# A change to a kernel

A Trainium2 kernel in raw Bass. Each change is traced through the code before it is run; then its result is given, and at the end why.

## The inputs

From the reference program:

~~~python
kernel_name = 'mk_adaln_d1_jaxref_r8_e971c3'
~~~

The reference program's inputs, by name, type and shape:

~~~text
L0_attn_x: float32 [1, 2048, 256]
L0_attn_w_qa: float32 [256, 96]
L0_attn_q_a_norm_w: float32 [96]
L0_attn_w_qb: float32 [96, 3072]
L0_attn_w_kva: float32 [256, 128]
L0_attn_kv_a_norm_w: float32 [64]
L0_attn_w_kvb: float32 [64, 4096]
L0_attn_w_o: float32 [2048, 256]
L0_ffn_w_gate: float32 [256, 8]
L0_ffn_wi_0: float32 [8, 256, 128]
L0_ffn_wi_1: float32 [8, 256, 128]
L0_ffn_wo: float32 [8, 128, 256]
L0_c: float32 [1, 256]
L0_wmod: float32 [256, 1536]
~~~

## The kernel

This version passes the check below. Parts that the changes do not touch are left out, as marked.

~~~python
import math
from contextlib import ExitStack
import numpy as np
import concourse.bass as bass
import concourse.mybir as mybir
F32 = mybir.dt.float32
F32R = mybir.dt.float32r
BF16 = mybir.dt.bfloat16
F16 = mybir.dt.float16
U32 = mybir.dt.uint32
ACT = mybir.ActivationFunctionType
ALU = mybir.AluOpType
AXX = mybir.AxisListType.X
P = 128
S, D = 2048, 256
H, QL, KVL = 16, 96, 64
DN, DR, DV = 128, 64, 128
E, M = 8, 128
NT = S // P
NP = H // 2
KD = D // P
BT = 4
NB = NT // BT
BW = BT * P
SCALE = 1.0 / math.sqrt(DN + DR)
LN_EPS, RMS_EPS = 1e-5, 1e-6
# ... lines 27 to 32 left out
FIRST = []
# ... lines 34 to 37 left out
NC = len(CHUNKS)
FIRST.append(NC)
S_RING, P_RING, PT_RING, MX_RING = 5, 8, 5, 8
# ... lines 41 to 65 left out
    turn, at = divmod(s - FIRST[1], NC)
# ... lines 67 to 81 left out
def adaln_block_kernel(nc, x, w_qa, q_norm, w_qb, w_kva, kv_norm, w_kvb, w_o, w_gate, wi_0, wi_1, wo, c, wmod,
                       cos_t, sin_t, cos_k, sin_k, out):
    stack = ExitStack()
    def sb(scope, name, shape, dt=F32):
        return scope.enter_context(nc.sbuf_tensor(name, shape, dt))
    def sem(name):
        return stack.enter_context(nc.semaphore(name))
    with stack:
        bank = [stack.enter_context(nc.psum_tensor(f"bank{n}", [P, BW], F32)) for n in range(8)]
        lat = sb(stack, "lat", [P, NT, H * KVL])
        w_vo = sb(stack, "w_vo", [P, NP, D])
        rowsum = sb(stack, "rowsum", [P, NT, H + 2, 4])
        ident = sb(stack, "ident", [P, P])
        gates = sb(stack, "gates", [P, 2, D])
        modc = sb(stack, "modc", [P, 4, KD])
        neg_half = sb(stack, "neg_half", [P, 2 * BT])
        turnstile = sb(stack, "turnstile", [P, 1])
# ... lines 99 to 110 left out
        wq_dram = nc.dram_tensor("wq_parts", (2, NP + 1, QL, 3 * P), F32, kind="Internal").ap()
# ... lines 112 to 115 left out
def prepare(nc, sb, sem, k):
    bank, lat, ident, modc, gates, neg_half = k["bank"], k["lat"], k["ident"], k["modc"], k["gates"], k["neg_half"]
    turnstile = k["turnstile"]
    w_vo, wq_dram, values, ident16, mask16 = k["w_vo"], k["wq_dram"], k["values"], k["ident16"], k["mask16"]
    kt = [(k["kt_a_hi"], k["kt_a_lo"]), (k["kt_b_hi"], k["kt_b_lo"]), (k["ql_hi"], k["ql_lo"])]
    with ExitStack() as own:
        flat = lat[:, :, :].rearrange("p t n -> p (t n)")
# ... lines 123 to 130 left out
        xs = sb(own, "xs", [P, NT, D])
# ... lines 132 to 142 left out
        stats = sb(own, "stats", [P, BT, 6])
        mv = sb(own, "mv", [P, BT, 2])
        rstd = sb(own, "rstd", [P, BT])
# ... lines 146 to 151 left out
        xn = xn_place[:, 0:BT * D].rearrange("p (t n) -> p t n", t=BT)
        qn = xn_place[:, BT * D:BT * (D + QL)].rearrange("p (t n) -> p t n", t=BT)
        ht = ht_place.rearrange("p (k n) -> p k n", k=KD)
# ... lines 155 to 178 left out
        for at, hd in ((KVL, 0), (P, 1)):
            moves += [(at, 0, even[:, :, hd], 1.0), (at, 1, odd[:, :, hd], 1.0)]
        for at, hd in ((2 * P, 1), (2 * P + DR, 0)):
# ... lines 182 to 190 left out
        with nc.Block() as block:
# ... lines 192 to 359 left out
            def _(pe):
# ... lines 361 to 388 left out
                for g in range(2):
                    for j in range(8):
                        last = pe.matmul(bank[g][0:QL, j * KVL:j * KVL + KVL], wqb_t[:, 8 * g + j, :], wk_t[:, 8 * g + j, :],
# ... lines 392 to 394 left out
                for n in range(NP // 2):
                    for j in range(4):
                        h = 4 * n + j
                        last = pe.matmul(bank[2 + n][(h % 2) * KVL:(h % 2) * KVL + KVL, (j // 2) * D:(j // 2) * D + D],
# ... lines 399 to 403 left out
                with pe.Fori(0, NB) as b:
                    pe.wait_ge(xn_ok, b * BT + BT)
                    for kd in range(KD):
                        for t in range(BT):
                            last = pe.transpose(bank[kd][:, t * P:t * P + P], xn[:, t, kd * P:kd * P + P], ident[:, :])
                        last.then_inc(xt_mm, 1)
                    pe.wait_ge(ht_ok, b * KD + KD)
                    for t in range(BT):
                        for kd in range(KD):
                            last = pe.matmul(bank[2 + t][:, 0:QL + KVL + DR], ht[:, kd, t * P:t * P + P], wa[:, kd, :],
# ... lines 414 to 416 left out
                    for n, at in enumerate((0, KVL)):
                        for t in range(BT):
                            last = pe.transpose(bank[6 + n][:, t * P:t * P + P], kk[:, t, at:at + P], ident[:, :])
                        last.then_inc(kk_mm, 1)
                    for t in range(BT):
                        last = pe.transpose(bank[0][0:QL, t * P:t * P + P], qn[:, t, :], ident[:, :])
                    last.then_inc(kk_mm, 1)
def attend(nc, sb, sem, k):
    bank, lat, rowsum, ident, wq_dram, values = k["bank"], k["lat"], k["rowsum"], k["ident"], k["wq_dram"], k["values"]
# ... lines 426 to 430 left out
    with ExitStack() as own:
        wq = [sb(own, f"wq_pair_{p}", [QL, 3 * P], F32R) for p in ("hi", "lo")]
# ... lines 433 to 465 left out
        def query_products(pe, g, part, use):
            w = [wq[p][:, part * P:part * P + P] for p in range(2)]
            x = [ql[p][:, g].rearrange("p t n -> p (t n)") for p in range(2)]
            for n, (a, b) in enumerate(((0, 0), (0, 1), (1, 0))):
                last = pe.matmul(bank_of(use)[:, :], w[a], x[b], start=(n == 0), stop=(n == 2))
            last.then_inc(use_done, 1)
        ROT, PLAIN = (slice(DR, P), slice(0, DR)), (slice(0, DR), slice(DR, P))
        def query_cosine(dve, g, part, use):
            at = slice(g * BW, g * BW + BW)
# ... lines 475 to 482 left out
        def query_sum(dve, hd):
            dve.tensor_tensor(out=qf[ROT[hd], hd, :], in0=qf[ROT[hd], hd, :], in1=qs[ROT[hd], :], op=ALU.add).then_inc(q_sum, 1)
        def query_high(act, g, hd, n):
            act.wait_ge(q_sum, n * 2 + (hd + 1))
            act.activation(q_hi[:, g % 2, hd, :], qf[:, hd, :], ACT.Copy).then_inc(q_hi_ok, 1)
        def query_low(pool, g, hd, n):
            pool.wait_ge(q_hi_ok, n * 2 + (hd + 1))
            pool.tensor_tensor(out=q_lo[:, g % 2, hd, :], in0=qf[:, hd, :], in1=q_hi[:, g % 2, hd, :].bitcast(F32),
                               op=ALU.subtract).then_inc(q_lo_ok, 1)
        with nc.Block() as block:
            @block.sync
            def _(sp):
                for part in range(2):
                    sp.dma_start(wq[part][:, :].bitcast(F32), wq_dram[part, 0]).then_inc(wq_in, 16)
                with sp.Fori(0, NP) as hp:
                    sp.wait_ge(use_done, hp * NU + (BASE_USES + USE["q", NG - 2, 2] + 1))
                    for part in range(2):
                        sp.dma_start(wq[part][:, :].bitcast(F32),
                                     wq_dram[part, bass.ds(hp + 1, 1)].rearrange("g p n -> (g p) n")).then_inc(wq_in, 16)
                sp.wait_ge(wq_in, 32 * (NP + 1))
            @block.gpsimd
            def _(pool):
                pool.memset(rowsum[:, :, :, :], 0.0).then_inc(zeroed, 1)
                for hd in range(2):
                    query_low(pool, 0, hd, 0)
                def low_parts(hp, s):
# ... lines 509 to 511 left out
                    pool.tensor_tensor(out=pt_lo[:, s % PT_RING, 0:n], in0=full, in1=cut(full),
                                       op=ALU.subtract).then_inc(low_ok["p"], 1)
# ... lines 514 to 516 left out
                with pool.Fori(0, NP) as hp:
# ... lines 518 to 525 left out
            def _(act):
                act.sem_inc(exp_done, CREDIT)
                act.sem_inc(bank_read["a"], CREDIT)
# ... lines 529 to 534 left out
                def exponentials(hp, s):
# ... lines 536 to 541 left out
                    act.activation(probs[:, s % P_RING, 0:n * P], s_bank[s % S_RING][:, 0:n * P], ACT.Exp,
                                   bias=shift[:, item % MX_RING:item % MX_RING + 1],
                                   accum_out=rowsum[:, i, h, c:c + 1] if hp is None else
                                   rowsum[:, i, bass.ds(hp * 2 + (2 * ahead + h), 1), c]).then_inc(exp_done, 1)
                def evacuate(hp, s):
# ... lines 547 to 549 left out
                    act.activation(pt[:, s % PT_RING, 0:n * P], bank_of(u)[:, 0:n * P], ACT.Copy).then_inc(bank_read["a"], 1)
# ... lines 551 to 563 left out
                with act.Fori(0, NP) as hp:
# ... lines 565 to 576 left out
            def _(dve):
                dve.sem_inc(bank_read["v"], CREDIT)
                dve.sem_inc(sum_read, 1)
# ... lines 580 to 586 left out
                def maximum(hp, item):
                    slot, chunks = item % MX_RING, chunks_of(item)
                    for s in chunks:
# ... lines 590 to 592 left out
                        if len(chunks) > 1:
                            dve.tensor_reduce(out=mx[:, slot, c:c + 1], in_=of, axis=AXX, op=ALU.max).then_inc(chunk_max, 1)
                        else:
                            dve.tensor_reduce(out=nmx[:, slot:slot + 1], in_=of, axis=AXX, op=ALU.max,
                                              negate=True).then_inc(row_max, 1)
                    if len(chunks) > 1:
                        ahead, s = divmod(chunks[-1], NC)
                        dve.wait_ge(chunk_max, count((ahead * len(MANY) + MANY.index(s) + 1), hp, len(MANY)))
                        dve.tensor_reduce(out=nmx[:, slot:slot + 1], in_=mx[:, slot, 0:len(chunks)], axis=AXX, op=ALU.max,
                                          negate=True).then_inc(row_max, 1)
                    dve.wait_ge(row_max, count(item + 1, hp, NI))
                    dve.tensor_scalar(shift[:, slot:slot + 1], nmx[:, slot:slot + 1], P_SHIFT, None, ALU.add).then_inc(max_ok, 1)
                def move(hp, item):
                    for s in chunks_of(item):
# ... lines 607 to 612 left out
                        if low_on_vector(s):
                            wait_read(dve, hp, u)
                            dve.tensor_tensor(out=pt_lo[:, s % PT_RING, 0:n * P], in0=full, in1=cut(full),
                                              op=ALU.subtract).then_inc(low_ok["v"], 1)
# ... lines 617 to 620 left out
                with dve.Fori(0, NP) as hp:
                    for r in ROUNDS:
# ... lines 623 to 631 left out
                        dve.tensor_reduce(out=lat[:, i, bass.ds(hp * (2 * KVL) + h * KVL, KVL)],
                                          in_=o_bank[:, 0:2 * KVL].rearrange("p (a n) -> p n a", a=2), axis=AXX,
                                          op=ALU.add).then_inc(sum_read, 1)
# ... lines 635 to 640 left out
            def _(pe):
                pe.sem_inc(use_done, CREDIT)
                pe.sem_inc(pv_done, CREDIT)
# ... lines 644 to 651 left out
                def scores(hp, item):
# ... lines 653 to 658 left out
                    for s in chunks_of(item):
                        _, c, n = CHUNKS[s % NC]
                        to = s_bank[s % S_RING]
                        cols = max(n * P, 2 * P)
                        at = slice(c * BW, c * BW + cols)
                        keys = [kt_hi[h][:, at], kt_lo[h][:, at]]
                        diagonal = s == chunks_of(item)[-1]
                        pe.wait_ge(exp_done, count(CREDIT + s - S_RING + 1, hp, NC))
                        for m, (a, b) in enumerate(((0, 0), (0, 1), (1, 0))):
                            last = pe.matmul(to[:, 0:cols], q[a], keys[b], start=(m == 0), stop=(m == 2 and not diagonal))
                        if diagonal:
                            last = pe.matmul(to[:, (n - 1) * P:n * P], ident16[:, :], mask16[:, :], start=False, stop=True)
                        last.then_inc(sc_done, 1)
                def transpose(hp, s):
                    u, n = use_of(s), CHUNKS[s % NC][2]
                    pe.wait_ge(exp_done, count(CREDIT + s + 1, hp, NC))
                    if not (hp is None and s < 2):
                        wait_read(pe, hp, u - 2)
                    for j in range(n):
                        last = pe.transpose(bank_of(u)[:, j * P:j * P + P], probs[:, s % P_RING, j * P:j * P + P], ident[:, :])
                    last.then_inc(use_done, 1)
                def weigh(hp, s):
                    item, c, n = CHUNKS[s]
                    e = "v" if low_on_vector(s) else "p"
                    pe.wait_ge(low_ok[e], hp * LOWS[e] + lows(e, s + 1))
                    if s == FIRST[item]:
                        pe.wait_ge(sum_read, hp * NI + (item + 1))
                    for j in range(n):
                        key = 4 * c + j
                        high = cut(pt[:, s % PT_RING, j * P:j * P + P])
                        end = s == FIRST[item + 1] - 1 and j == n - 1
                        pe.matmul(o_bank[:, 0:2 * KVL], high, values[:, key, :], start=(c == 0 and j == 0), stop=False)
                        last = pe.matmul(o_bank[:, 0:KVL], pt_lo[:, s % PT_RING, j * P:j * P + P], values[:, key, 0:KVL],
                                         start=False, stop=end)
                    last.then_inc(pv_done, 1)
# ... lines 694 to 697 left out
                with pe.Fori(0, NP) as hp:
                    for r in ROUNDS:
                        scores(hp, r)
                        new, old = chunks_of(r - 1), chunks_of(r - 2)
                        while new or old:
                            for s in new[:2]:
                                transpose(hp, s)
                            for s in old[:2]:
                                weigh(hp, s)
                            new, old = new[2:], old[2:]
                        for c, part in prep_parts(r):
                            if c == NG - 1 and part == 0:
                                pe.wait_ge(wq_in, hp * 32 + 64)
                            use = USE["q", c, part]
                            wait_read(pe, hp, use - 2)
                            query_products(pe, (c + 1) % NG, part, use)
def cut(a):
# ... lines 715 to 736 stand in the diff
        top = sb(own, "top", [P, BT, 8])
        top_at = sb(own, "top_at", [P, BT, 8], U32)
        top_f = sb(own, "top_f", [P, BT, 2])
        gap = sb(own, "gap", [P, BT])
        ratio = sb(own, "ratio", [P, BT])
# ... lines 742 to 929 stand in the diff
    inv = (np.float32(1.0) / np.float32(10000.0) ** (np.arange(0, DR, 2, dtype=np.float32) / np.float32(DR))).astype(np.float32)
    freqs = np.outer(np.arange(S, dtype=np.float32), inv).astype(np.float32)
    emb = np.concatenate((freqs, freqs), -1)
    return np.cos(emb).astype(np.float32), np.sin(emb).astype(np.float32)
def kernel(**inputs):
    import concourse.bacc as bacc
    from concourse.bass_utils import run_bass_kernel_spmd
    nc = bacc.Bacc("TRN2", target_bir_lowering=False, num_devices=1)
    cos, sin = rotary_tables()
    signs = np.where(np.arange(DR) % 2 == 0, np.float32(-1), np.float32(1))
# ... lines 940 to 944 left out
    out = nc.dram_tensor("out_0", (1, S, D), F32, kind="ExternalOutput").ap()
# ... lines 946 to 948 left out
~~~

## The check

Each version is built for the chip and then run in the instruction-level simulator with its race detector on. The run must end, and the outputs must be finite and agree with the reference within bounds. A version can fail by a data race, a semaphore race, a deadlock, NaN or inf, wrong values, a read of memory that it has not written, or a refusal by the build. The simulator fills memory that was never written with NaN and refuses most reads of bytes that still belong to an earlier tile.

## Change 1, to the kernel above

~~~diff
--- before.py
+++ after.py
@@ -715,22 +715,35 @@
     return a.bitcast(BF16).rearrange("p (n e) -> p n e", e=2)[:, :, 1]
 def experts(nc, sb, sem, k):
     bank, lat, rowsum, ident, gates = k["bank"], k["lat"], k["rowsum"], k["ident"], k["gates"]
-    modc, neg_half, w_vo, turnstile = k["modc"], k["neg_half"], k["w_vo"], k["turnstile"]
+    modc, neg_half, turnstile = k["modc"], k["neg_half"], k["turnstile"]
+    up_bank = ((bank[0], bank[1]), (bank[6], bank[7]))
+    down_bank, front_bank = bank[2:4], bank[4:6]
     with ExitStack() as own:
         xs = sb(own, "xs_again", [P, NT, D])
-        wi = [sb(own, f"wi_{n}", [P, KD, E, M]) for n in range(2)]
-        wo = sb(own, "wo_sb", [P, E, D])
+        w_vo = k["w_vo"]
+        wvo_hi = sb(own, "wvo_hi", [P, NP, D], F32R)
+        wvo_lo = sb(own, "wvo_lo", [P, NP, D], F32R)
+        wi_hi = [sb(own, f"wi_{n}_hi", [P, KD, E, M], F32R) for n in range(2)]
+        wi_lo = [sb(own, f"wi_{n}_lo", [P, KD, E, M], F32R) for n in range(2)]
+        wo_hi = sb(own, "wo_hi", [P, E, D], F32R)
+        wo_lo = sb(own, "wo_lo", [P, E, D], F32R)
+        wo = w_vo
         wg = sb(own, "wg", [P, KD, E])
-        den = sb(own, "den", [P, BT, H])
-        rden = sb(own, "rden", [P, BT, H])
+        rden = sb(own, "rden", [P, NT, H])
         lat_n = sb(own, "lat_n", [P, 2, H, KVL])
-        lat_t = sb(own, "lat_t", [P, 2, NP, P])
-        y = sb(own, "y", [P, BT, D])
+        lat_hi = sb(own, "lat_hi", [P, NP, P], F32R)
+        lat_lo = sb(own, "lat_lo", [P, NP, P], F32R)
         stats = sb(own, "stats2", [P, BT, 6])
         mv = sb(own, "mv2", [P, BT, 2])
         rstd = sb(own, "rstd2", [P, BT])
         xn = sb(own, "xn2", [P, BT, D])
         ht = sb(own, "ht2", [P, KD, BW])
+        ht_hi = sb(own, "ht2_hi", [P, KD, BW], F32R)
+        ht_lo = sb(own, "ht2_lo", [P, KD, BW], F32R)
+        silu = sb(own, "expert_silu", [P, 2, BW])
+        stage = [xn[:, :, :].rearrange("p t (a m) -> p (t a) m", m=M), ht[:, :, :].rearrange("p k (a m) -> p (k a) m", m=M),
+                 silu[:, :, :].rearrange("p k (a m) -> p (k a) m", m=M)]
+        pieces = [(n, kd) for n in range(2) for kd in range(KD)]
         places = sb(own, "places", [P, E], mybir.dt.int32)
         placesf = sb(own, "placesf", [P, E])
         logits = sb(own, "logits", [P, BT, E])
@@ -742,188 +755,356 @@
         total = sb(own, "total", [P, BT])
         first_w = sb(own, "first_w", [P, BT])
         second_w = sb(own, "second_w", [P, BT])
+        route1 = sb(own, "route1", [P, BT, E])
+        route2 = sb(own, "route2", [P, BT, E])
         route = sb(own, "route", [P, BT, E])
-        route2 = sb(own, "route2", [P, BT, E])
-        silu = sb(own, "silu", [P, 2, BW])
-        inner = sb(own, "inner", [P, 2, BW])
-        names = ("x2_in wi_in wo_in wg_in place_i place_f wo_ok den_ok rden_ok latn_ok latt_mm latt_ok att_mm y_ok st2_ok mv2_ok "
-                 "var2_ok rstd2_ok xn2_ok xt2_mm ht2_ok lg_mm lg_ok top_ok at_ok gap_ok ratio_ok tot_ok w1_ok w2_ok topf_ok "
-                 "route_a route_ok up_mm silu_ok inner_ok down_mm down_read out_ok").split()
-        q = {n: sem(n) for n in names}
+        inner = silu
+        inner_hi = sb(own, "inner_hi", [P, 2, BW], F32R)
+        inner_lo = sb(own, "inner_lo", [P, 2, BW], F32R)
+        dma = {n: sem(n) for n in "x2_in wi_in wo_in wg_in out_ok".split()}
+        place_i, place_f = sem("place_i"), sem("place_f")
+        whole_ok, w_hi, w_lo = sem("whole_ok"), sem("w_hi"), sem("w_lo")
+        den_ok, rden_ok, latn_ok = sem("den_ok"), sem("rden_ok"), sem("latn_ok")
+        flipped = sem("flipped")
+        lath_ok, latl_ok = sem("lath_ok"), sem("latl_ok")
+        att_mm, y_ok = sem("att_mm"), sem("y_ok")
+        st2_ok, mv2_ok, var2_ok, rstd2_ok, xn2_ok = (sem(n) for n in ("st2_ok", "mv2_ok", "var2_ok", "rstd2_ok", "xn2_ok"))
+        xt2_mm, ht2_ok, hth_ok, htl_ok = sem("xt2_mm"), sem("ht2_ok"), sem("hth_ok"), sem("htl_ok")
+        lg_mm, lg_ok, top_ok, gap_ok, at_ok, topf_ok = (sem(n) for n in ("lg_mm", "lg_ok", "top_ok", "gap_ok", "at_ok", "topf_ok"))
+        ratio_ok, tot_ok, w1_ok, w2_ok = sem("ratio_ok"), sem("tot_ok"), sem("w1_ok"), sem("w2_ok")
+        routes, route_ok = sem("routes"), sem("route_ok")
+        up_mm = sem("up_mm")
+        silu_ok = sem("silu_ok")
+        inner_ok = sem("inner_ok")
+        inh_ok, inl_ok = sem("inh_ok"), sem("inl_ok")
+        down_mm = sem("down_mm")
+        down_read = sem("down_read")
+        PASSES = ((0, 0), (0, 1), (1, 0))
+        front_tile = {e: e for e in range(BT)}
+        NORM_AT, LOGITS_AT = BT + 1, BT + 2
         with nc.Block() as block:
             @block.sync
             def _(sp):
-                sp.dma_start(xs[:, :, :], k["x"].rearrange("a (t p) d -> p (a t) d", p=P)).then_inc(q["x2_in"], 16)
-                sp.dma_start(wg[:, :, :], k["w_gate"].rearrange("(k p) e -> p k e", p=P)).then_inc(q["wg_in"], 16)
-                sp.dma_start(wo[:, :, :], k["wo"].rearrange("e p d -> p e d")).then_inc(q["wo_in"], 16)
-                for n, w in enumerate(("wi_0", "wi_1")):
-                    for kd in range(KD):
-                        sp.dma_start(wi[n][:, kd], k[w].rearrange("e (k p) m -> k p e m", p=P)[kd]).then_inc(q["wi_in"], 16)
+                sp.dma_start(xs[:, :, :], k["x"].rearrange("a (t p) d -> p (a t) d", p=P)).then_inc(dma["x2_in"], 16)
+                for i, (n, kd) in enumerate(pieces):
+                    if i == len(stage):
+                        sp.wait_ge(w_lo, 1)
+                        sp.dma_start(wo[:, :, :], k["wo"].rearrange("e p d -> p e d")).then_inc(dma["wo_in"], 16)
+                    if i >= len(stage):
+                        sp.wait_ge(w_lo, 2 + i - len(stage))
+                    sp.dma_start(stage[i % len(stage)], k[f"wi_{n}"].rearrange("e (k p) m -> k p e m", p=P)[kd]).then_inc(dma["wi_in"], 16)
+                sp.dma_start(wg[:, :, :], k["w_gate"].rearrange("(k p) e -> p k e", p=P)).then_inc(dma["wg_in"], 16)
                 rows = k["out"].rearrange("a (t p) d -> p (a t) d", p=P)
                 with sp.Fori(0, NB) as b:
-                    sp.wait_ge(q["down_read"], b * (BT * E) + BT * E)
-                    sp.dma_start(rows[:, bass.ds(b * BT, BT), :], y[:, :, :]).then_inc(q["out_ok"], 16)
-                sp.wait_ge(q["out_ok"], 16 * NB)
+                    sp.wait_ge(down_read, b * (BT * E) + (BT + BT * E))
+                    sp.dma_start(rows[:, bass.ds(b * BT, BT), :], xs[:, bass.ds(b * BT, BT), :]).then_inc(dma["out_ok"], 16)
+                sp.wait_ge(dma["out_ok"], 16 * NB)
             @block.gpsimd
             def _(pool):
-                pool.iota(places[:, :], pattern=[[1, E]], base=0, channel_multiplier=0).then_inc(q["place_i"], 1)
-                pool.wait_ge(q["place_i"], 1)
-                pool.tensor_copy(placesf[:, :], places[:, :]).then_inc(q["place_f"], 1)
-                pool.wait_ge(q["wo_in"], 16)
-                for e in range(E):
-                    pool.tensor_tensor(out=wo[:, e, :], in0=wo[:, e, :], in1=gates[:, 1, :], op=ALU.mult).then_inc(q["wo_ok"], 1)
-                with pool.Fori(0, NB) as b:
-                    pool.wait_ge(q["var2_ok"], b + 1)
-                    pool.tensor_tensor(out=rstd[:, :], in0=rstd[:, :], in1=neg_half[:, 0:BT], op=ALU.pow).then_inc(q["rstd2_ok"], 1)
+                pool.iota(places[:, :], pattern=[[1, E]], base=0, channel_multiplier=0).then_inc(place_i, 1)
+                pool.wait_ge(place_i, 1)
+                pool.tensor_copy(placesf[:, :], places[:, :]).then_inc(place_f, 1)
+                pool.wait_ge(rden_ok, 1)
+                with pool.Fori(0, NB) as f:
+                    for t in range(BT):
+                        pool.wait_ge(flipped, f * (2 * BT) + (2 * t + 2))
+                        tile = bass.ds(f * BT + t, 1)
+                        pool.tensor_tensor(out=lat_n[:, t % 2], in0=lat[:, tile, :].rearrange("p a (h n) -> p (a h) n", h=H),
+                                           in1=rden[:, tile, :].rearrange("p a h -> p (a h)").unsqueeze(2).to_broadcast([P, H, KVL]),
+                                           op=ALU.mult).then_inc(latn_ok, 1)
+                    pool.wait_ge(var2_ok, f + 1)
+                    pool.tensor_tensor(out=rstd[:, :], in0=rstd[:, :], in1=neg_half[:, 0:BT], op=ALU.pow).then_inc(rstd2_ok, 1)
             @block.scalar
             def _(act):
-                with act.Fori(0, NB) as b:
-                    for t in range(BT):
-                        for half in range(2):
-                            act.wait_ge(q["latt_mm"], b * 8 + (2 * t + half + 1))
-                            if t >= 2:
-                                act.wait_ge(q["att_mm"], b * BT + (t - 1))
-                            act.activation(lat_t[:, t % 2, 4 * half:4 * half + 4, :],
-                                           bank[half][:, :].rearrange("p (j n) -> p j n", n=P), ACT.Copy).then_inc(q["latt_ok"], 1)
+                def flip_high(f, t, first=False):
+                    if not (first and t == 0):
+                        act.wait_ge(att_mm, f * BT + t)
+                    for half in range(2):
+                        act.wait_ge(flipped, f * (2 * BT) + (4 + 2 * t + half + 1))
+                        act.activation(lat_hi[:, 4 * half:4 * half + 4, :].rearrange("p j n -> p (j n)"),
+                                       front_bank[half][:, :], ACT.Copy).then_inc(lath_ok, 1)
+                def normed(f):
                     for kd in range(KD):
-                        act.wait_ge(q["xt2_mm"], b * KD + (kd + 1))
-                        act.activation(ht[:, kd, :], bank[4 + kd][:, :], ACT.Identity, scale=modc[:, 3, kd:kd + 1],
-                                       bias=modc[:, 2, kd:kd + 1]).then_inc(q["ht2_ok"], 1)
-                    act.wait_ge(q["gap_ok"], b + 1)
-                    act.activation(ratio[:, :], gap[:, :], ACT.Exp).then_inc(q["ratio_ok"], 1)
+                        act.wait_ge(xt2_mm, f * KD + (kd + 1))
+                        act.activation(ht[:, kd, :], front_bank[kd][:, :], ACT.Identity, scale=modc[:, 3, kd:kd + 1],
+                                       bias=modc[:, 2, kd:kd + 1]).then_inc(ht2_ok, 1)
+                def normed_high(f):
+                    act.wait_ge(ht2_ok, f * KD + KD)
+                    for kd in range(KD):
+                        act.activation(ht_hi[:, kd, :], ht[:, kd, :], ACT.Copy).then_inc(hth_ok, 1)
+                def weight_ratio(f):
+                    act.wait_ge(gap_ok, f + 1)
+                    act.activation(ratio[:, :], gap[:, :], ACT.Exp).then_inc(ratio_ok, 1)
+                def expert_silu(b, e):
+                    act.wait_ge(up_mm, b * E + (e + 1))
+                    act.wait_ge(inl_ok, b * E + (e + 1))
+                    act.activation(silu[:, e % 2, :], up_bank[e % 2][0][:, :], ACT.Silu).then_inc(silu_ok, 1)
+                def expert_high(b, e):
+                    act.wait_ge(inner_ok, b * E + (2 + e + 1))
+                    act.wait_ge(down_mm, b * (BT * E) + BT * (e + 1))
+                    act.activation(inner_hi[:, e % 2, :], inner[:, e % 2, :], ACT.Copy).then_inc(inh_ok, 1)
+                def turn(b, last):
+                    f = b + 1
                     for e in range(E):
-                        act.wait_ge(q["up_mm"], b * E + (e + 1))
-                        if e >= 2:
-                            act.wait_ge(q["inner_ok"], b * E + (e - 1))
-                        act.activation(silu[:, e % 2, :], bank[(0, 6)[e % 2]][:, :], ACT.Silu).then_inc(q["silu_ok"], 1)
+                        if e in front_tile and not last:
+                            flip_high(f, front_tile[e])
+                        if e < E - 1:
+                            expert_silu(b, e + 1)
+                            if e == LOGITS_AT and not last:
+                                normed_high(f)
+                            expert_high(b, e + 1)
+                        elif not last:
+                            expert_silu(f, 0)
+                            expert_high(f, 0)
+                            weight_ratio(f)
+                        if e == NORM_AT and not last:
+                            normed(f)
+                act.activation(wvo_hi[:, :, :], w_vo[:, :, :], ACT.Copy).then_inc(w_hi, 1)
+                flip_high(0, 0, True)
+                for i, (n, kd) in enumerate(pieces):
+                    act.wait_ge(dma["wi_in"], 16 * (i + 1))
+                    act.activation(wi_hi[n][:, kd], stage[i % len(stage)], ACT.Copy).then_inc(w_hi, 1)
+                    if i == 1:
+                        flip_high(0, 1, True)
+                flip_high(0, 2, True)
+                act.wait_ge(whole_ok, 1)
+                act.activation(wo_hi[:, :, :], wo[:, :, :], ACT.Copy).then_inc(w_hi, 1)
+                flip_high(0, 3, True)
+                normed(0)
+                normed_high(0)
+                weight_ratio(0)
+                expert_silu(0, 0)
+                expert_high(0, 0)
+                with act.Fori(0, NB - 1) as b:
+                    turn(b, False)
+                turn(NB - 1, True)
             @block.vector
             def _(dve):
-                dve.wait_ge(q["x2_in"], 16)
-                dve.wait_ge(q["place_f"], 1)
-                with dve.Fori(0, NB) as b:
-                    dve.tensor_reduce(out=den[:, :, :], in_=rowsum[:, bass.ds(b * BT, BT), 0:H, :], axis=AXX,
-                                      op=ALU.add).then_inc(q["den_ok"], 1)
-                    dve.wait_ge(q["den_ok"], b + 1)
-                    dve.reciprocal(rden[:, :, :], den[:, :, :]).then_inc(q["rden_ok"], 1)
-                    dve.wait_ge(q["rden_ok"], b + 1)
-                    for t in range(BT):
-                        if t >= 2:
-                            dve.wait_ge(q["latt_mm"], b * 8 + (2 * t - 2))
-                        dve.tensor_tensor(out=lat_n[:, t % 2], in0=lat[:, bass.ds(b * BT + t, 1), :].rearrange(
-                            "p a (h n) -> p (a h) n", h=H), in1=rden[:, t, :].unsqueeze(2).to_broadcast([P, H, KVL]),
-                            op=ALU.mult).then_inc(q["latn_ok"], 1)
-                    with_x = xs[:, bass.ds(b * BT, BT), :]
-                    for t in range(BT):
-                        dve.wait_ge(q["att_mm"], b * BT + (t + 1))
-                        dve.tensor_tensor(out=y[:, t, :], in0=bank[2 + t % 2][:, 0:D], in1=with_x[:, t, :],
-                                          op=ALU.add).then_inc(q["y_ok"], 1)
-                    for t in range(BT):
-                        dve.wait_ge(q["y_ok"], b * BT + (t + 1))
-                        dve.bn_stats(stats[:, t, :], y[:, t, :]).then_inc(q["st2_ok"], 1)
-                    dve.wait_ge(q["st2_ok"], b * BT + BT)
+                def flip_low(f, t, first=False):
+                    if not (first and t == 0):
+                        dve.wait_ge(att_mm, f * BT + t)
+                    for half in range(2):
+                        dve.wait_ge(lath_ok, f * (2 * BT) + (2 * t + half + 1))
+                        hi = lat_hi[:, 4 * half:4 * half + 4, :].rearrange("p j n -> p (j n)")
+                        dve.tensor_tensor(out=lat_lo[:, 4 * half:4 * half + 4, :].rearrange("p j n -> p (j n)"),
+                                          in0=front_bank[half][:, :], in1=hi.bitcast(F32), op=ALU.subtract).then_inc(latl_ok, 1)
+                def add_attention(f, t):
+                    tile = xs[:, bass.ds(f * BT + t, 1), :].rearrange("p a d -> p (a d)")
+                    dve.wait_ge(att_mm, f * BT + (t + 1))
+                    dve.tensor_tensor(out=tile, in0=front_bank[0][:, 0:D], in1=tile, op=ALU.add).then_inc(y_ok, 1)
+                    dve.wait_ge(y_ok, f * BT + (t + 1))
                     dve.memset(turnstile[:, :], 0.0)
-                    for t in range(BT):
-                        dve.bn_aggr(mv[:, t, :], stats[:, t, :]).then_inc(q["mv2_ok"], 1)
-                    dve.wait_ge(q["mv2_ok"], b * BT + BT)
-                    dve.tensor_scalar(rstd[:, :], mv[:, :, 1], LN_EPS, None, ALU.add).then_inc(q["var2_ok"], 1)
-                    dve.wait_ge(q["rstd2_ok"], b + 1)
-                    for t in range(BT):
-                        dve.tensor_scalar(xn[:, t, :], y[:, t, :], mv[:, t, 0:1], rstd[:, t:t + 1], ALU.subtract,
-                                          ALU.mult).then_inc(q["xn2_ok"], 1)
-                    dve.wait_ge(q["lg_mm"], b + 1)
-                    dve.tensor_copy(logits[:, :, :], bank[3][:, 0:BT * E].rearrange("p (t e) -> p t e", e=E)).then_inc(q["lg_ok"], 1)
-                    dve.wait_ge(q["lg_ok"], b + 1)
+                    dve.bn_stats(stats[:, t, :], tile).then_inc(st2_ok, 1)
+                def normalise(f):
+                    dve.wait_ge(st2_ok, f * BT + BT)
                     dve.memset(turnstile[:, :], 0.0)
                     for t in range(BT):
-                        dve.max(top[:, t, :], logits[:, t, :]).then_inc(q["top_ok"], 1)
-                    dve.wait_ge(q["top_ok"], b * BT + BT)
-                    dve.tensor_tensor(out=gap[:, :], in0=top[:, :, 1], in1=top[:, :, 0], op=ALU.subtract).then_inc(q["gap_ok"], 1)
-                    for t in range(BT):
-                        dve.max_index(top_at[:, t, :], top[:, t, :], logits[:, t, :]).then_inc(q["at_ok"], 1)
-                    dve.wait_ge(q["at_ok"], b * BT + BT)
-                    dve.tensor_copy(top_f[:, :, :], top_at[:, :, 0:2]).then_inc(q["topf_ok"], 1)
-                    dve.wait_ge(q["ratio_ok"], b + 1)
-                    dve.tensor_scalar(total[:, :], ratio[:, :], 1.0, None, ALU.add).then_inc(q["tot_ok"], 1)
-                    dve.wait_ge(q["tot_ok"], b + 1)
-                    dve.reciprocal(first_w[:, :], total[:, :]).then_inc(q["w1_ok"], 1)
-                    dve.wait_ge(q["w1_ok"], b + 1)
-                    dve.tensor_tensor(out=second_w[:, :], in0=ratio[:, :], in1=first_w[:, :], op=ALU.mult).then_inc(q["w2_ok"], 1)
-                    dve.wait_ge(q["topf_ok"], b + 1)
-                    dve.wait_ge(q["w2_ok"], b + 1)
-                    for t in range(BT):
-                        for n, (to, w) in enumerate(((route, first_w), (route2, second_w))):
+                        dve.bn_aggr(mv[:, t, :], stats[:, t, :]).then_inc(mv2_ok, 1)
+                    dve.wait_ge(mv2_ok, f * BT + BT)
+                    dve.tensor_scalar(rstd[:, :], mv[:, :, 1], LN_EPS, None, ALU.add).then_inc(var2_ok, 1)
+                    dve.wait_ge(rstd2_ok, f + 1)
+                    for t in range(BT):
+                        tile = xs[:, bass.ds(f * BT + t, 1), :].rearrange("p a d -> p (a d)")
+                        dve.tensor_scalar(xn[:, t, :], tile, mv[:, t, 0:1], rstd[:, t:t + 1], ALU.subtract,
+                                          ALU.mult).then_inc(xn2_ok, 1)
+                def normed_low(f):
+                    for kd in range(KD):
+                        dve.wait_ge(hth_ok, f * KD + (kd + 1))
+                        dve.tensor_tensor(out=ht_lo[:, kd, :], in0=ht[:, kd, :], in1=ht_hi[:, kd, :].bitcast(F32),
+                                          op=ALU.subtract).then_inc(htl_ok, 1)
+                def choose(f):
+                    dve.wait_ge(lg_mm, f + 1)
+                    dve.tensor_copy(logits[:, :, :], front_bank[0][:, 0:BT * E].rearrange("p (t e) -> p t e", e=E)).then_inc(lg_ok, 1)
+                    dve.wait_ge(lg_ok, f + 1)
+                    dve.memset(turnstile[:, :], 0.0)
+                    for t in range(BT):
+                        dve.max(top[:, t, :], logits[:, t, :]).then_inc(top_ok, 1)
+                    dve.wait_ge(top_ok, f * BT + BT)
+                    dve.tensor_tensor(out=gap[:, :], in0=top[:, :, 1], in1=top[:, :, 0], op=ALU.subtract).then_inc(gap_ok, 1)
+                    for t in range(BT):
+                        dve.max_index(top_at[:, t, :], top[:, t, :], logits[:, t, :]).then_inc(at_ok, 1)
+                    dve.wait_ge(at_ok, f * BT + BT)
+                    dve.tensor_copy(top_f[:, :, :], top_at[:, :, 0:2]).then_inc(topf_ok, 1)
+                def weigh(f):
+                    dve.wait_ge(ratio_ok, f + 1)
+                    dve.tensor_scalar(total[:, :], ratio[:, :], 1.0, None, ALU.add).then_inc(tot_ok, 1)
+                    dve.wait_ge(tot_ok, f + 1)
+                    dve.reciprocal(first_w[:, :], total[:, :]).then_inc(w1_ok, 1)
+                    dve.wait_ge(w1_ok, f + 1)
+                    dve.tensor_tensor(out=second_w[:, :], in0=ratio[:, :], in1=first_w[:, :], op=ALU.mult).then_inc(w2_ok, 1)
+                    dve.wait_ge(topf_ok, f + 1)
+                    dve.wait_ge(w2_ok, f + 1)
+                    for t in range(BT):
+                        for n, (to, w) in enumerate(((route1, first_w), (route2, second_w))):
                             dve.tensor_scalar(to[:, t, :], placesf[:, :], top_f[:, t, n:n + 1], w[:, t:t + 1], ALU.is_equal,
-                                              ALU.mult).then_inc(q["route_a"], 1)
-                    dve.wait_ge(q["route_a"], b * (2 * BT) + 2 * BT)
-                    dve.tensor_tensor(out=route[:, :, :], in0=route[:, :, :], in1=route2[:, :, :], op=ALU.add).then_inc(q["route_ok"], 1)
-                    dve.wait_ge(q["route_ok"], b + 1)
+                                              ALU.mult).then_inc(routes, 1)
+                    dve.wait_ge(routes, f * (2 * BT) + 2 * BT)
+                    dve.tensor_tensor(out=route[:, :, :], in0=route1[:, :, :], in1=route2[:, :, :], op=ALU.add).then_inc(route_ok, 1)
+                def expert_inner(b, e):
+                    dve.wait_ge(silu_ok, b * E + (e + 1))
+                    dve.tensor_tensor(out=inner[:, e % 2, :], in0=silu[:, e % 2, :], in1=up_bank[e % 2][1][:, :],
+                                      op=ALU.mult).then_inc(inner_ok, 1)
+                def expert_low(b, e):
+                    dve.wait_ge(inh_ok, b * E + (e + 1))
+                    dve.tensor_tensor(out=inner_lo[:, e % 2, :], in0=inner[:, e % 2, :], in1=inner_hi[:, e % 2, :].bitcast(F32),
+                                      op=ALU.subtract).then_inc(inl_ok, 1)
+                def expert_add(b, e):
+                    for t in range(BT):
+                        tile = xs[:, bass.ds(b * BT + t, 1), :].rearrange("p a d -> p (a d)")
+                        dve.wait_ge(down_mm, b * (BT * E) + (2 * BT + BT * e + t + 1))
+                        dve.scalar_tensor_tensor(out=tile, in0=down_bank[t // 2][:, (t % 2) * D:(t % 2) * D + D],
+                                                 scalar=route[:, t, e:e + 1], in1=tile, op0=ALU.mult,
+                                                 op1=ALU.add).then_inc(down_read, 1)
+                def turn(b, last):
+                    f = b + 1
+                    dve.wait_ge(route_ok, f)
                     for e in range(E):
-                        dve.wait_ge(q["silu_ok"], b * E + (e + 1))
-                        dve.tensor_tensor(out=inner[:, e % 2, :], in0=silu[:, e % 2, :], in1=bank[(1, 7)[e % 2]][:, :],
-                                          op=ALU.mult).then_inc(q["inner_ok"], 1)
-                        for t in range(BT):
-                            dve.wait_ge(q["down_mm"], b * (BT * E) + (BT * e + t + 1))
-                            dve.scalar_tensor_tensor(out=y[:, t, :], in0=bank[2 + t][:, 0:D], scalar=route[:, t, e:e + 1],
-                                                     in1=y[:, t, :], op0=ALU.mult, op1=ALU.add).then_inc(q["down_read"], 1)
-                    dve.wait_ge(q["out_ok"], b * 16 + 16)
+                        if e in front_tile and not last:
+                            flip_low(f, front_tile[e])
+                        if e < E - 1:
+                            expert_inner(b, e + 1)
+                            if e == LOGITS_AT and not last:
+                                normed_low(f)
+                            expert_low(b, e + 1)
+                        elif not last:
+                            expert_inner(f, 0)
+                            expert_low(f, 0)
+                        if e in front_tile and not last:
+                            add_attention(f, front_tile[e])
+                        expert_add(b, e)
+                        if e == NORM_AT - 1 and not last:
+                            normalise(f)
+                        if e == LOGITS_AT and not last:
+                            choose(f)
+                    if not last:
+                        weigh(f)
+                dve.sem_inc(inner_ok, 2)
+                dve.sem_inc(inl_ok, 2)
+                dve.sem_inc(down_read, BT)
+                dve.tensor_reduce(out=rden[:, :, :], in_=rowsum[:, :, 0:H, :], axis=AXX, op=ALU.add).then_inc(den_ok, 1)
+                dve.wait_ge(den_ok, 1)
+                dve.reciprocal(rden[:, :, :], rden[:, :, :]).then_inc(rden_ok, 1)
+                dve.wait_ge(w_hi, 1)
+                dve.tensor_tensor(out=wvo_lo[:, :, :], in0=w_vo[:, :, :], in1=wvo_hi[:, :, :].bitcast(F32),
+                                  op=ALU.subtract).then_inc(w_lo, 1)
+                flip_low(0, 0, True)
+                dve.wait_ge(dma["wo_in"], 16)
+                dve.tensor_tensor(out=wo[:, :, :], in0=wo[:, :, :],
+                                  in1=gates[:, 1:2, :].to_broadcast([P, E, D]), op=ALU.mult).then_inc(whole_ok, 1)
+                dve.wait_ge(dma["x2_in"], 16)
+                add_attention(0, 0)
+                for n in range(2):
+                    flip_low(0, n + 1, True)
+                    for kd in range(KD):
+                        i = pieces.index((n, kd))
+                        dve.wait_ge(w_hi, 2 + i)
+                        dve.tensor_tensor(out=wi_lo[n][:, kd], in0=stage[i % len(stage)], in1=wi_hi[n][:, kd].bitcast(F32),
+                                          op=ALU.subtract).then_inc(w_lo, 1)
+                    add_attention(0, n + 1)
+                dve.wait_ge(w_hi, 6)
+                dve.tensor_tensor(out=wo_lo[:, :, :], in0=wo[:, :, :], in1=wo_hi[:, :, :].bitcast(F32),
+                                  op=ALU.subtract).then_inc(w_lo, 1)
+                flip_low(0, 3, True)
+                add_attention(0, 3)
+                normalise(0)
+                normed_low(0)
+                dve.wait_ge(place_f, 1)
+                choose(0)
+                expert_inner(0, 0)
+                expert_low(0, 0)
+                weigh(0)
+                with dve.Fori(0, NB - 1) as b:
+                    turn(b, False)
+                turn(NB - 1, True)
             @block.tensor
             def _(pe):
-                pe.wait_ge(q["wg_in"], 16)
-                pe.wait_ge(q["wi_in"], 16 * 2 * KD)
-                pe.wait_ge(q["wo_ok"], E)
-                with pe.Fori(0, NB) as b:
-                    def flip(t):
-                        pe.wait_ge(q["latn_ok"], b * BT + (t + 1))
-                        flat = lat_n[:, t % 2].rearrange("p h n -> p (h n)")
-                        for half in range(2):
-                            if t >= 1:
-                                pe.wait_ge(q["latt_ok"], b * 8 + (2 * t - 1 + half))
-                            for j in range(4):
-                                at = (4 * half + j) * P
-                                last = pe.transpose(bank[half][:, j * P:j * P + P], flat[:, at:at + P], ident[:, :])
-                            last.then_inc(q["latt_mm"], 1)
-                    def project(t):
-                        pe.wait_ge(q["latt_ok"], b * 8 + (2 * t + 2))
-                        if t >= 2:
-                            pe.wait_ge(q["y_ok"], b * BT + (t - 1))
-                        for g in range(NP):
-                            last = pe.matmul(bank[2 + t % 2][:, 0:D], lat_t[:, t % 2, g, :], w_vo[:, g, :], start=(g == 0),
-                                             stop=(g == NP - 1))
-                        last.then_inc(q["att_mm"], 1)
-                    for t in range(BT):
-                        flip(t)
-                        project(t)
-                    pe.wait_ge(q["xn2_ok"], b * BT + BT)
+                def flip(f, t):
+                    pe.wait_ge(latn_ok, f * BT + (t + 1))
+                    if t > 0:
+                        pe.wait_ge(y_ok, f * BT + t)
+                    flat = lat_n[:, t % 2].rearrange("p h n -> p (h n)")
+                    for half in range(2):
+                        for j in range(4):
+                            at = (4 * half + j) * P
+                            last = pe.transpose(front_bank[half][:, j * P:j * P + P], flat[:, at:at + P], ident[:, :])
+                        last.then_inc(flipped, 1)
+                def project(f, t):
+                    pe.wait_ge(lath_ok, f * (2 * BT) + (2 * t + 2))
+                    pe.wait_ge(latl_ok, f * (2 * BT) + (2 * t + 2))
+                    for g in range(NP):
+                        for a, w in PASSES:
+                            last = pe.matmul(front_bank[0][:, 0:D], (lat_hi, lat_lo)[a][:, g, :], (wvo_hi, wvo_lo)[w][:, g, :],
+                                             start=(g == 0 and a == w), stop=(g == NP - 1 and a == 1))
+                    last.then_inc(att_mm, 1)
+                def flip_normed(f):
+                    pe.wait_ge(xn2_ok, f * BT + BT)
                     for kd in range(KD):
                         for t in range(BT):
-                            last = pe.transpose(bank[4 + kd][:, t * P:t * P + P], xn[:, t, kd * P:kd * P + P], ident[:, :])
-                        last.then_inc(q["xt2_mm"], 1)
-                    pe.wait_ge(q["ht2_ok"], b * KD + KD)
+                            last = pe.transpose(front_bank[kd][:, t * P:t * P + P], xn[:, t, kd * P:kd * P + P], ident[:, :])
+                        last.then_inc(xt2_mm, 1)
+                def gate(f):
+                    pe.wait_ge(ht2_ok, f * KD + KD)
                     for t in range(BT):
                         for kd in range(KD):
-                            last = pe.matmul(bank[3][:, t * E:t * E + E], ht[:, kd, t * P:t * P + P], wg[:, kd, :],
+                            last = pe.matmul(front_bank[0][:, t * E:t * E + E], ht[:, kd, t * P:t * P + P], wg[:, kd, :],
                                              start=(kd == 0), stop=(kd == KD - 1))
-                    last.then_inc(q["lg_mm"], 1)
-                    def up(e):
-                        if e >= 2:
-                            pe.wait_ge(q["inner_ok"], b * E + (e - 1))
-                        for n in range(2):
-                            for kd in range(KD):
-                                last = pe.matmul(bank[((0, 6)[e % 2], (1, 7)[e % 2])[n]][:, :], wi[n][:, kd, e, :], ht[:, kd, :],
-                                                 start=(kd == 0), stop=(kd == KD - 1))
-                        last.then_inc(q["up_mm"], 1)
-                    up(0)
+                    last.then_inc(lg_mm, 1)
+                def up(b, e):
+                    if e == 0:
+                        pe.wait_ge(hth_ok, b * KD + KD)
+                        pe.wait_ge(htl_ok, b * KD + KD)
+                    pe.wait_ge(inner_ok, b * E + (e + 1))
+                    for n in range(2):
+                        for kd in range(KD):
+                            for w, x in PASSES:
+                                last = pe.matmul(up_bank[e % 2][n][:, :], (wi_hi, wi_lo)[w][n][:, kd, e, :],
+                                                 (ht_hi, ht_lo)[x][:, kd, :], start=(kd == 0 and w == x),
+                                                 stop=(kd == KD - 1 and w == 1))
+                    last.then_inc(up_mm, 1)
+                def down(b, e):
+                    pe.wait_ge(inh_ok, b * E + (e + 1))
+                    pe.wait_ge(inl_ok, b * E + (2 + e + 1))
+                    for t in range(BT):
+                        if t % 2 == 0:
+                            pe.wait_ge(down_read, b * (BT * E) + (BT * e + t + 2))
+                        to = down_bank[t // 2][:, (t % 2) * D:(t % 2) * D + D]
+                        for a, w in PASSES:
+                            last = pe.matmul(to, (inner_hi, inner_lo)[a][:, e % 2, t * P:t * P + P], (wo_hi, wo_lo)[w][:, e, :],
+                                             start=(a == w), stop=(a == 1))
+                        last.then_inc(down_mm, 1)
+                def turn(b, last):
+                    f = b + 1
                     for e in range(E):
-                        if e + 1 < E:
-                            up(e + 1)
-                        pe.wait_ge(q["inner_ok"], b * E + (e + 1))
-                        for t in range(BT):
-                            if e >= 1:
-                                pe.wait_ge(q["down_read"], b * (BT * E) + (BT * (e - 1) + t + 1))
-                            else:
-                                pe.wait_ge(q["lg_ok"], b + 1)
-                            pe.matmul(bank[2 + t][:, 0:D], inner[:, e % 2, t * P:t * P + P], wo[:, e, :], start=True,
-                                      stop=True).then_inc(q["down_mm"], 1)
+                        if e in front_tile and not last:
+                            if front_tile[e] == 0:
+                                pe.wait_ge(lg_ok, f)
+                            flip(f, front_tile[e])
+                        if e < E - 1:
+                            up(b, e + 1)
+                        elif not last:
+                            up(f, 0)
+                        if e in front_tile and not last:
+                            project(f, front_tile[e])
+                        if e == NORM_AT and not last:
+                            flip_normed(f)
+                        if e == LOGITS_AT and not last:
+                            gate(f)
+                        down(b, e)
+                pe.sem_inc(flipped, 4)
+                pe.sem_inc(down_mm, 2 * BT)
+                for t in range(BT):
+                    flip(0, t)
+                    if t == 0:
+                        pe.wait_ge(w_lo, 1)
+                    project(0, t)
+                flip_normed(0)
+                pe.wait_ge(dma["wg_in"], 16)
+                gate(0)
+                pe.wait_ge(w_lo, 2 + 2 * KD)
+                up(0, 0)
+                with pe.Fori(0, NB - 1) as b:
+                    turn(b, False)
+                turn(NB - 1, True)
 NAMES = ["L0_attn_x", "L0_attn_w_qa", "L0_attn_q_a_norm_w", "L0_attn_w_qb", "L0_attn_w_kva", "L0_attn_kv_a_norm_w",
          "L0_attn_w_kvb", "L0_attn_w_o", "L0_ffn_w_gate", "L0_ffn_wi_0", "L0_ffn_wi_1", "L0_ffn_wo", "L0_c", "L0_wmod"]
 def rotary_tables():
~~~

### Trace

1. The diff, in order.
 - Setup: `up_bank` = banks (0,1) and (6,7), `down_bank` = 2 and 3, `front_bank` = 4 and 5. High/low F32R copies of w_vo, wi, wo, lat, ht and inner are added. `wo = w_vo`, `inner = silu`, and `stage` lies over xn, ht and silu.
 - Semaphores: separate names; credits on `flipped` (4), `down_mm` (8), `inner_ok` (2), `inl_ok` (2) and `down_read` (4).
 - sync: staged weight loads on `wi_in`; output goes from `xs`.
 - gpsimd: makes `lat_n`.
 - scalar and vector: split each operand into high and low, with block f's front work placed inside block b's experts.
 - tensor: three passes per product in `project`, `up` and `down`, and two `down` tiles per bank.

2. Does it fit? The printed persistent tensors take 65536 + 8192 + 4608 + 512 + 2048 + 68 = 80964 bytes. The expert tensors: xs 16384, wvo 16384, wi 32768, wo 16384, wg and rden 1088, lat_n 8192, lat_hi/lo 8192, xn and ht 8192, ht_hi/lo 8192, silu 4096, inner_hi/lo 8192, small ones 1088, together 129152. The sum is 210116, against about 212,800 usable. About 2,700 bytes remain; the scopes of `ident16`, `mask16` and the keys are in left-out lines. No overflow follows from the printed lines.

3. Does the `wo` alias destroy w_vo too early? The load waits `w_lo` 1, the increment of the `wvo_lo` subtraction, which itself waited `w_hi` 1. Projection reads only `wvo_hi` and `wvo_lo`. [P, NP, D] and [P, E, D] are both 8 by 256. This closes.

4. Staging. Pieces 0, 1, 2 go to xn, ht, silu; piece 3 goes to xn after `w_lo` 2, which is piece 0's subtraction. `w_hi` runs 1 (wvo), 2 to 5 (pieces), 6 (wo), and `w_lo` likewise. `pe.wait_ge(w_lo, 2 + 2 * KD)` is 6, so all weights exist before `up(0, 0)`. xn is rewritten by vector after its own piece 3; silu and ht are rewritten behind `up_mm` and `xt2_mm`, both later than the subtractions.

5. Can `act.wait_ge(dma["wi_in"], 16 * (i + 1))` be met by other loads? Pieces 0 to 2 are issued with no wait between them, on one semaphore. The Trainium skill's DMA page states that completion is not FIFO per issuing engine and that two loads in flight sharing a semaphore can fill each other's count. On the chip this is a real weakness for i = 0 and 1. Whether the check treats loads of one queue as ordered is not shown, so this remains a possible semaphore race.

6. Start-up order. Pool: `rden_ok`, then `flipped` 2 and 4 are covered by the credit; t=2 needs 6, tile 0's flips, matching slot 0. At f=1, t=0 needs 10, six real flips, so tile 2 has left slot 0. Vector: wvo_lo, flip_low(0,0), wo scaling, add 0, flip_low(0,1), pieces 0 and 1. Scalar does flip_high(0,1) after piece 1 and needs piece 3 only afterwards; sync releases piece 3 with `w_lo` 2. No cycle.

7. Front banks. `flip(f,t)` for t>0 waits `y_ok` f*4+t, so bank 4 was read by the add; bank 5 was read by flip_low before that. At t=0 in a turn it waits `lg_ok` f, the logits copy. `project` waits both halves' `lath_ok` and `latl_ok`. `flip_normed` waits all `xn2_ok`, behind add 3; `gate` waits `ht2_ok`. Scalar and vector read different halves' banks, since flip_low(half) follows flip_high(half). These close.

8. ht copies and experts. `normed_high(f)` stands after `expert_silu(b, 7)`, which waited `up_mm` 8b+8, so every up of b has read ht_hi. `normed_low(f)` stands after `expert_inner(b, 7)`, ordered by the same event through `silu_ok`. `up(b,e)` waits `inner_ok` 8b+e+1; less credit 2, inners through e-2 are done and their bank pair is free. For silu, `inl_ok` gives lows through e-2. `expert_high` waits `down_mm` 32b+4(e+1); less 8, downs through e-2 have left inner_hi. The wrap from e=7 to (f,0) keeps the same arithmetic.

9. Are two tiles in one down bank kept apart from the reader? Writer: at t=0, `pe.wait_ge(down_read, b * (BT * E) + (BT * e + t + 2))`. For b=0, e=1 this is 6; less credit 4, reads of e=0 at t=0 and 1 are done. At t=2 it is 8, all four reads. So PE starts in a bank only when both its tiles have been read. At t=1 and t=3 there is no wait.

10. Reader: `dve.wait_ge(down_mm, b * (BT * E) + (2 * BT + BT * e + t + 1))`. For b=0, e=0, t=0 this is 9; less credit 8, only tile 0 is finished. Vector then reads `down_bank[0][:, 0:256]`, bank 2. PE goes straight on to tile 1: three matmuls to `down_bank[0][:, 256:512]`, bank 2, all partitions. Nothing orders them: tile 1 waits for no read, and the read waits only for tile 0. The columns are disjoint, so data would survive `start` clearing written bits. The Trainium skill's PSUM page, however, makes two engines in one bank and quadrant a collision even at disjoint columns, and asks for guards by bank.

11. Does another edge close it? Middle trip b=1, e=3, t=2: PE waits 50 (32+12+6), the read of tile 2 waits 32+8+12+3 = 55, real 47; PE's tile 3 is real 48 and unordered with it. Last trip b=3, e=7 is the same. `inner_ok`, `inl_ok` and `route_ok` concern other tensors and come before. The gap repeats in every expert for tiles 0/1 and 2/3.

12. Output: sync waits `down_read` 32b+36, credit 4 plus 32 reads, so xs is final. Accumulation of xs over e is ordered through the next down's `down_read`. This closes.

13. The remaining faults are the unguarded bank sharing of steps 9 to 11, present on every schedule as an unordered pair, and the shared load semaphore of step 5, whose treatment depends on queue order in the check. The first ranks higher. The forecast is a PSUM bank conflict between the vector read of an even down tile and PE's write of its odd neighbour.

Verdict before the run: it fails with a data race (chance of passing: 17 in 100).

### Result

The version failed with a semaphore race.

~~~text
SemaphoreRace: Activation (I-5694) waits for semaphore $161 wi_in >= 16, which can be met by SP (I-5561) (incremented it to 16) and also by SP (I-5563) (incremented it to 48): on hardware the wait may pass after either.
~~~

## Trying a fix

Step 5 found this fault. The message's Activation wait `wi_in >= 16` is piece 0's; SP I-5561 and I-5563 match pieces 0 and 2, unordered. A repair needs one semaphore per piece; `out_ok` is only awaited at its full total.

~~~diff
--- before.py
+++ after.py
@@ -762,5 +762,6 @@
         inner_hi = sb(own, "inner_hi", [P, 2, BW], F32R)
         inner_lo = sb(own, "inner_lo", [P, 2, BW], F32R)
-        dma = {n: sem(n) for n in "x2_in wi_in wo_in wg_in out_ok".split()}
+        dma = {n: sem(n) for n in "x2_in wo_in wg_in out_ok".split()}
+        wi_in = [sem(f"wi_in_{i}") for i in range(len(pieces))]
         place_i, place_f = sem("place_i"), sem("place_f")
         whole_ok, w_hi, w_lo = sem("whole_ok"), sem("w_hi"), sem("w_lo")
@@ -793,5 +794,5 @@
                     if i >= len(stage):
                         sp.wait_ge(w_lo, 2 + i - len(stage))
-                    sp.dma_start(stage[i % len(stage)], k[f"wi_{n}"].rearrange("e (k p) m -> k p e m", p=P)[kd]).then_inc(dma["wi_in"], 16)
+                    sp.dma_start(stage[i % len(stage)], k[f"wi_{n}"].rearrange("e (k p) m -> k p e m", p=P)[kd]).then_inc(wi_in[i], 16)
                 sp.dma_start(wg[:, :, :], k["w_gate"].rearrange("(k p) e -> p k e", p=P)).then_inc(dma["wg_in"], 16)
                 rows = k["out"].rearrange("a (t p) d -> p (a t) d", p=P)
@@ -863,5 +864,5 @@
                 flip_high(0, 0, True)
                 for i, (n, kd) in enumerate(pieces):
-                    act.wait_ge(dma["wi_in"], 16 * (i + 1))
+                    act.wait_ge(wi_in[i], 16)
                     act.activation(wi_hi[n][:, kd], stage[i % len(stage)], ACT.Copy).then_inc(w_hi, 1)
                     if i == 1:
~~~

Each wait now has a single load that can meet it, and the vector subtractions follow through `w_hi`. Three semaphores more are allocated; `wi_in` was number 161, so they likely fit. The schedule is otherwise unchanged. The main risk is the fault of steps 9 to 11, the shared down bank, which the first message may have hidden. Its columns are disjoint, so a check that compares bytes would accept it. Chance of passing: 77 in 100.

The patched version failed with a data race.

~~~text
PsumBankConflict: PSUM bank conflict (core 0): DVE READ(bank2) and the earlier PE WRITE(bank2) both use PSUM bank 2, partitions 0-31, and nothing orders them: the earlier instruction is PE instruction #9458 and engine DVE is only synchronized with PE instructions through #9455. Two engines may not access one 2048-byte PSUM bank within the same 32-partition quadrant at the same time, reads included and whether or not their bytes overlap (here partitions 0-127 on PE and 0-127 on DVE): the bank is one single-ported RAM per partition and the hardware does not arbitrate. On trn2 the NEFF runs to completion and NRT reports TRAINIUM_NC_ERROR_TYPE_PSUM_COLLISION (NRT_EXEC_COMPLETED_WITH_ERR, code 1004), a colliding read can return corrupted data and a colliding Activation or DVE write is mostly dropped; measured for every pairing of a PE write, an Activation read or write and a DVE read or write in one block, clean across quadrants and across banks. Order the two with a semaphore wait, or put them on different banks. (neuron-cc's scheduler fences such pairs, in a pass concourse does not run;
~~~

### A second try, on top of the first

The `wi_in` race is gone, and the fault of steps 9 to 11 that it hid now shows. DVE reads `bank2` knowing PE only through #9455, while PE instruction #9458 also writes bank 2. The distance of three fits the three `PASSES` of one tile. In `expert_add` the wait `2 * BT + BT * e + t + 1` covers tile t alone, less credit 8, and `down` starts the odd tile with no wait. The change's `down_bank[t // 2]` put both in one bank. The read must wait for the bank's last tile, count `2 * (t // 2) + 2`. The writer's side is right already: its wait at even t covers both reads. Making PE wait before the odd tile instead would deadlock against a read that waits for both tiles.

~~~diff
--- before.py
+++ after.py
@@ -953,5 +953,5 @@
                     for t in range(BT):
                         tile = xs[:, bass.ds(b * BT + t, 1), :].rearrange("p a d -> p (a d)")
-                        dve.wait_ge(down_mm, b * (BT * E) + (2 * BT + BT * e + t + 1))
+                        dve.wait_ge(down_mm, b * (BT * E) + (2 * BT + BT * e + 2 * (t // 2) + 2))
                         dve.scalar_tensor_tensor(out=tile, in0=down_bank[t // 2][:, (t % 2) * D:(t % 2) * D + D],
                                                  scalar=route[:, t, e:e + 1], in1=tile, op0=ALU.mult,
~~~

For e=0 the four waits become 10, 10, 12, 12, real tiles 2, 2, 4, 4, so each bank is finished before vector enters it. PE re-enters only after both reads. No cycle arises: neither tile of a pair needs a read of that pair. The up and front banks are handed over whole, by `up_mm`, `flipped`, `latl_ok`, `y_ok` and `lg_ok`. The remaining risk is a fault elsewhere that this message hid, or the values. Chance of passing: 86 in 100.

The patched version passed the check.

The first try ran the semaphore list alone: the semaphore race was no longer reported, and the bank conflict was. This run adds the bank wait and passes. The bank wait was not tested alone, and the patched version was not run on a chip. Both cure. Given up is only vector's read of an even tile beside PE's write of its odd neighbour in one bank, which was the fault. The first try's "A repair needs one semaphore per piece" is too strong: one per `stage` slot would do, since piece 3 is issued after piece 0's wait. The second try's remark on a deadlock holds only if both waits are made. With the read left waiting for its own tile, a PE wait for the even tile's read before the odd tile would order the pair too.

## Why change 1 failed

For the loads, an increment that a wait does not count is safe only when ordered after that wait or after the increments it counts. Pieces 1 and 2 are issued with no wait after piece 0, so their increments are ordered after neither for the wait `wi_in >= 16`. The Trainium skill's DMA page gives the reason: each 16 is a sum of separate engine completions. Before the change, the one wait asked for `16 * 2 * KD`, the total.

For the banks, the rule goes by bank and quadrant, as the second message states, and the read of an even tile was not ordered against PE's write of its odd neighbour. Before the change, `bank[2 + t]` gave each tile its own bank.

On a chip, `wi_hi` could be copied from a half-landed `stage`.

The trace in hindsight. Step 5 found the first cause, then left it open with "Whether the check treats loads of one queue as ordered is not shown", and step 13 ranked it second. The page it cited already denies such an order, and the check lists a semaphore race. It also stands at start-up, before any `expert_add`.

Step 5 also limited the weakness to i = 0 and 1. At i = 2 the wait is 48, while piece 3 may be in flight after `w_lo` 2. Only i = 3, waiting for 64, needs all four loads.

Steps 9, 10 and 11 found the second fault, and the first try's run reported it once the loads were cured. Both faults were real, and step 13 erred only in which would be reported first.

Step 11 miscounts: for b=1, e=3, t=2 the PE wait is 32+12+2+2 = 48, not 50. Less the credit of 4 that is 44, all reads through e=2. Its conclusion stands.

To carry over. When several DMA loads on one semaphore can be in flight together, check every wait below the total that they can bring it to; a wait for one load's share does not prove that this load has landed. When a change puts two tiles in one PSUM bank and the same partitions, order every read by another engine against every write to that bank, not only against its own tile: the reader can wait for the bank's last write, or the writer for the read.
